# Adaptive-norm transformer block: linear attention, feed-forward, shared and routed experts

A Trainium2 kernel in raw Bass, and a series of changes to it. Each change is traced through the code, then its result is given.

Each engine has its own instruction stream, and hand-placed semaphores are all that orders them. The scalar, vector and tensor blocks first run the attention loop over row chunks, then the feed-forward, the router and the shared expert for `G` groups and `B` batches. The gpsimd block scatters token rows into `xdisp` through the `rows` table, and `schedule` on the vector engine builds the tables `tile_e`, `tile_row` and `out_row` for `NT` = 39 expert tiles. In the tile phase the sync block loads tiles from `xdisp` into three `xt` slots, a four-stage `pipeline` on the tensor, scalar and vector engines computes them, and sync stores `yt` into `ydisp`, counting finished stores in `landed`. Gpsimd then gathers rows of `ydisp`, the vector engine combines them, and sync stores the output; earlier, nine DMAs have filled `ydisp` from the zeroed buffer `blank`, counted by `blanked`.

## The inputs

The reference program's inputs, by name, type and shape:

~~~text
L0_attn_batch: float32 [2, 1024, 128]
L0_attn_Wq: float32 [128, 128]
L0_attn_Wk: float32 [128, 128]
L0_attn_Wv: float32 [128, 128]
L0_attn_Wo: float32 [128, 128]
L0_attn_omega: float32 [128, 64]
L0_attn_W1: float32 [128, 512]
L0_attn_b1: float32 [512]
L0_attn_W2: float32 [512, 128]
L0_attn_b2: float32 [128]
L0_attn_gamma: float32 [128]
L0_attn_beta: float32 [128]
L0_ffn_shared_gate: float32 [256, 128]
L0_ffn_shared_up: float32 [256, 128]
L0_ffn_shared_down: float32 [128, 256]
L0_ffn_gate_w: float32 [8, 128, 256]
L0_ffn_up_w: float32 [8, 128, 256]
L0_ffn_down_w: float32 [8, 256, 128]
L0_ffn_router_w: float32 [8, 128]
L0_ffn_routing_bias: float32 [8]
L0_c: float32 [2, 128]
L0_wmod: float32 [128, 768]
~~~

## The kernel

This version passes the check below. Parts that the changes do not touch are left out, as marked.

~~~python
from contextlib import ExitStack
import concourse.bass as bass
from concourse import mybir
P = 128
F32 = mybir.dt.float32
F32R = mybir.dt.float32r
BF16 = mybir.dt.bfloat16
I32 = mybir.dt.int32
ALU = mybir.AluOpType
ACT = mybir.ActivationFunctionType
AX = mybir.AxisListType
LN_EPS = 1e-5
ATTN_LN_EPS = 1e6
FEAT_EPS = 1e-6
def adaln_block(nc, xdisp, ydisp, x, wq, wk, wv, wo, omega, w1, b1, w2, b2, gamma, beta,
                sh_gate, sh_up, sh_down, gate_w, up_w, down_w, router_w, routing_bias,
                c, wmod, out):
    B, S, D = x.shape
    M, DH = omega.shape
    H = D // DH
    HB = DFF_BLOCKS = w1.shape[1] // P
    E, _, I = gate_w.shape
    IB = I // P
    C = S // P
    TG = 4
    G = C // TG
    NV = DH + 1
    INV_SQRT_M = float(M) ** -0.5
    QK_SCALE = float(DH) ** -0.25
    U = G * B
    TT = B * TG
    T = B * S
    RB = T // P + 1
    NT = (2 * T + E * (P - 1)) // P
    NU = NT - 2 * T // P + 1
    YB = ydisp.shape[0] // P
    YN = 2 * C
    NBUF = 3
# ... lines 39 to 41 left out
    with ExitStack() as ctx:
        def sb(name, shape, dt=F32):
            return ctx.enter_context(nc.sbuf_tensor(name, shape, dt))
        def sem(name):
            return ctx.enter_context(nc.semaphore(name))
# ... lines 47 to 165 left out
        bank = [ctx.enter_context(nc.psum_tensor(f"bank{i}", [P, 512], F32)) for i in range(8)]
        bA, bB, bC, bD = ([bank[4 * b + k] for b in range(B)] for k in range(4))
        x_in = [sem(f"x_in{b}") for b in range(B)]
        vec_in, attn_in, mod_in, ffn_in, moe_in = map(sem, ("vec_in", "attn_in", "mod_in", "ffn_in", "moe_in"))
# ... lines 170 to 194 left out
        sel_ready, rank_done, rows_ready = sem("sel_ready"), sem("rank_done"), sem("rows_ready")
        cv_ready, cpos_done, onehot_ready, tab_done, tab_ready = (sem(n) for n in ("cv_ready", "cpos_done", "onehot_ready", "tab_done", "tab_ready"))
        blank_ready, blanked = sem("blank_ready"), sem("blanked")
        scattered, padded, zeros_ready, req_ready = sem("scattered"), sem("padded"), sem("zeros_ready"), sem("req_ready")
        wsplit = sem("wsplit")
        g_done, sil_ready, act_ready = sem("g_done"), sem("sil_ready"), sem("act_ready")
        ysh_done, base_ready = sem("ysh_done"), sem("base_ready")
        xt_in = [sem(f"xt_in{m}") for m in range(NBUF)]
        xT_tr, xhi_ready, xlo_ready = sem("xT_tr"), sem("xhi_ready"), sem("xlo_ready")
        gu_done, silt_ready, actt_ready = sem("gu_done"), sem("silt_ready"), sem("actt_ready")
        aT_tr, ahi_ready, alo_ready = sem("aT_tr"), sem("ahi_ready"), sem("alo_ready")
        yt_done, yt_ready = sem("yt_done"), sem("yt_ready")
        yt_out = [sem(f"yt_out{m}") for m in range(NBUF)]
        landed = sem("landed")
        gathered = [sem(f"gathered{i}") for i in range(G * TT)]
        fin_ready, stored = sem("fin_ready"), sem("stored")
        block = ctx.enter_context(nc.Block())
        RK = 64
        SC = 192
        XB = [6, 7, 6]
        def pipeline(eng, s0, s1, s2, s3):
            s0(0, 0, 0)
            s0(1, 1, 0), s1(0, 0)
            s0(2, 2, 0), s1(1, 1), s2(0, 0)
            with eng.Fori(0, NT // NBUF - 1) as i:
                for m in range(NBUF):
                    n = i * NBUF + m
                    s0(n + 3, m, i + 1)
                    s1(n + 2, (m + 2) % NBUF)
                    s2(n + 1, (m + 1) % NBUF)
                    s3(n, m, i)
            n = NT - NBUF
            s1(n + 2, 2), s2(n + 1, 1), s3(n, 0, n // NBUF)
            s2(n + 2, 2), s3(n + 1, 1, n // NBUF)
            s3(n + 2, 2, n // NBUF)
        @block.sync
        def _(sp):
            sp.dma_start(vec_rows[0:2, :], c).then_inc(vec_in, 16)
            sp.dma_start(vec_rows[2:3, :], gamma.rearrange("(a n) -> a n", a=1)).then_inc(vec_in, 16)
            sp.dma_start(vec_rows[3:4, :], beta.rearrange("(a n) -> a n", a=1)).then_inc(vec_in, 16)
            sp.dma_start(vec_rows[4:5, :], b2.rearrange("(a n) -> a n", a=1)).then_inc(vec_in, 16)
            sp.dma_start(vec_rows[5:5 + HB, :], b1.rearrange("(a n) -> a n", n=P)).then_inc(vec_in, 16)
            sp.dma_start(vec_rows[5 + HB:5 + HB + E, :], router_w).then_inc(vec_in, 16)
            for b in range(B):
                sp.dma_start(x_all[:, b, :, :], x[b].rearrange("(c p) d -> p c d", p=P)).then_inc(x_in[b], 16)
            sp.dma_start(w1_sb[:, :, :], w1.rearrange("d (j n) -> d j n", n=P)).then_inc(ffn_in, 16)
            sp.dma_start(w2_sb[:, :, :], w2.rearrange("(j p) n -> p j n", p=P)).then_inc(ffn_in, 16)
            sp.dma_start(gate_sb[:, :, :], gate_w.rearrange("e h i -> h e i")).then_inc(moe_in, 16)
            sp.dma_start(up_sb[:, :, :], up_w.rearrange("e h i -> h e i")).then_inc(moe_in, 16)
            sp.dma_start(down_sb[:, :, :, :], down_w.rearrange("e (j p) n -> p e j n", p=P)).then_inc(moe_in, 16)
            sp.wait_ge(blank_ready, 1)
            for r0 in range(0, YB, YN):
                sp.dma_start(ydisp[r0 * P:(r0 + YN) * P, :].rearrange("(p r) d -> p (r d)", p=P),
                             blank).then_inc(blanked, 16)
            sp.wait_ge(zeros_ready, 1)
            sp.dma_start(xdisp[E * RB * P:(E * RB + 1) * P, :], zeros[:, :]).then_inc(padded, 16)
            sp.wait_ge(tab_ready, 1)
            with sp.Fori(0, E) as e:
                r = sp.value_load(pad_row[0:1, bass.ds(e, 1)], min_val=0, max_val=E * RB * P - P)
                sp.dma_start(xdisp[bass.ds(r, P), :], zeros[:, :]).then_inc(padded, 16)
            def tile_rows(table, j, blocks):
                r = sp.value_load(table[0:1, bass.ds(j, 1)], min_val=0, max_val=(blocks - 1) * P)
                return bass.ds(r, P)
            def load(j, m):
                sp.dma_start(xt[m], xdisp[tile_rows(tile_row, j, E * RB + 1), :]).then_inc(xt_in[m], 16)
            def store(j, m):
                sp.wait_ge(yt_ready, j + 2)
                sp.dma_start(ydisp[tile_rows(out_row, j, YB), :], yt[m]).then_inc(yt_out[m], 16)
            for m in range(NBUF):
                sp.sem_inc(yt_out[m], 16)
            sp.sem_inc(yt_ready, 1)
            sp.wait_ge(scattered, 16 * 2 * G * TT)
            sp.wait_ge(padded, 16 * (E + 1))
            sp.wait_ge(blanked, 16 * YB // YN)
            for j in range(NBUF):
                load(j, j)
            for j in range(NBUF):
                sp.wait_ge(xT_tr, j + 1)
                load(NBUF + j, j)
            def step(j, m, turn, more):
                if more:
                    sp.wait_ge(xT_tr, j + NBUF + 1)
                    load(j + 2 * NBUF, m)
                store(j, m)
                last = (m - 1) % NBUF
                sp.wait_ge(yt_out[last], turn * 16 + (32 if m else 16))
                sp.sem_inc(landed, 1)
            with sp.Fori(0, NT // NBUF - 2) as i:
                for m in range(NBUF):
                    step(i * NBUF + m, m, i, True)
            for j in range(NT - 2 * NBUF, NT):
                step(j, j % NBUF, j // NBUF, False)
            sp.wait_ge(yt_out[NBUF - 1], 16 * (NT // NBUF + 1))
            sp.sem_inc(landed, 1)
            for u in range(U):
                k, b = divmod(u, B)
                sp.wait_ge(fin_ready, u + 1)
                sp.dma_start(out[b].rearrange("(c p) d -> p c d", p=P)[:, k * TG:(k + 1) * TG, :],
                             h_all[:, b, k * TG:(k + 1) * TG, :]).then_inc(stored, 16)
            sp.wait_ge(stored, 16 * U)
        @block.gpsimd
        def _(pool):
            nc.gpsimd.memset(blank, 0.0).then_inc(blank_ready, 1)
            nc.gpsimd.memset(ident[:, :], 0.0).then_inc(pl, 1)
            nc.gpsimd.memset(causal[:, :, :], 1.0).then_inc(pl, 1)
            nc.gpsimd.memset(tri[:, :], 1.0).then_inc(pl, 1)
            pool.wait_ge(pl, 3)
            nc.gpsimd.affine_select(out=ident[:, :], in_=ident[:, :], compare_op=ALU.not_equal, fill=1.0,
                                    base=0, pattern=[[-1, P]], channel_multiplier=1).then_inc(consts, 1)
            nc.gpsimd.affine_select(out=causal[:, :, :], in_=causal[:, :, :], compare_op=ALU.is_ge, fill=0.0,
                                    base=0, pattern=[[0, H], [1, P]], channel_multiplier=-1).then_inc(consts, 1)
            nc.gpsimd.affine_select(out=tri[:, :], in_=tri[:, :], compare_op=ALU.is_gt, fill=0.0,
                                    base=0, pattern=[[1, P]], channel_multiplier=-1)
            nc.gpsimd.iota(first8[:, :, :], pattern=[[0, TT], [-1, E]], base=E, channel_multiplier=0,
                           allow_small_or_imprecise_dtypes=True)
            nc.gpsimd.iota(iota_e[:, :], pattern=[[1, E]], base=0, channel_multiplier=0,
                           allow_small_or_imprecise_dtypes=True)
            nc.gpsimd.iota(iota_n[:, :], pattern=[[1, NT]], base=0, channel_multiplier=0,
                           allow_small_or_imprecise_dtypes=True)
            nc.gpsimd.iota(cbase[:, :], pattern=[[RB * P, E]], base=0, channel_multiplier=0,
                           allow_small_or_imprecise_dtypes=True)
            nc.gpsimd.iota(cand[:, :], pattern=[[0, 1]], base=0, channel_multiplier=1)
            nc.gpsimd.memset(ones[:, :], 1.0)
            nc.gpsimd.memset(sel[:, :, :], 0.0)
            nc.gpsimd.memset(cnt[:, :], 0.0)
            nc.gpsimd.memset(zeros[:, :], 0.0).then_inc(zeros_ready, 1)
            def stage(ci, first=False):
                for b in range(B):
                    nc.gpsimd.tensor_tensor(hmul[b][:, :], xn_all[:, b, bass.ds(ci, 1), :], mod[:, b, 1, :],
                                            ALU.mult).then_inc(pl, 1)
                    pool.wait_ge(pl, ci * 2 * B + 2 * b + 4)
                    nc.gpsimd.tensor_tensor(h_all[:, b, bass.ds(ci, 1), :], hmul[b][:, :], mod[:, b, 0, :],
                                            ALU.add).then_inc(pl, 1)
                    if not first:
                        pool.wait_ge(hT_tr, ci * B + b - B + 1)
                    nc.gpsimd.tensor_tensor(hst[b][:, :], hmul[b][:, :], mod[:, b, 0, :],
                                            ALU.add).then_inc(h_staged, 1)
            pool.wait_ge(xn_ready, 1)
            pool.wait_ge(mod_ready, 1)
            stage(0, first=True)
            with pool.Fori(1, C) as ci:
                stage(ci)
            pool.wait_ge(moe_in, 48)
            with pool.Fori(0, E) as e:
                parts = [(wgu, 0, I, gate_sb[:, bass.ds(e, 1), :]), (wgu, I, 2 * I, up_sb[:, bass.ds(e, 1), :]),
                         (wdn, 0, IB * P, down_sb[:, bass.ds(e, 1), :, :])]
                for w, lo, hi, src in parts:
                    nc.gpsimd.tensor_copy(w[0][:, bass.ds(e, 1), lo:hi], src).then_inc(wsplit, 1)
                pool.wait_ge(wsplit, e * 6 + 3)
                for w, lo, hi, src in parts:
                    nc.gpsimd.tensor_tensor(w[1][:, bass.ds(e, 1), lo:hi], src,
                                            w[0][:, bass.ds(e, 1), lo:hi].bitcast(F32),
                                            ALU.subtract).then_inc(wsplit, 1)
            for k in range(G):
                for b in range(B):
                    pool.wait_ge(x1n_ready, k * B + b + 1)
                    nc.gpsimd.tensor_tensor(h3[k][b][:, :, :], x1n[b][:, :, :],
                                            mod[:, b, 4, :].unsqueeze(1).to_broadcast([P, TG, P]),
                                            ALU.mult).then_inc(h3_mul, 1)
                    pool.wait_ge(h3_mul, k * B + b + 1)
                    nc.gpsimd.tensor_tensor(h3[k][b][:, :, :], h3[k][b][:, :, :],
                                            mod[:, b, 3, :].unsqueeze(1).to_broadcast([P, TG, P]),
                                            ALU.add).then_inc(h3_ready, 1)
                pool.wait_ge(h3_ready, (k + 1) * B)
                pool.wait_ge(rows_ready, k + 1)
                for t in range(TT):
                    for i in range(2):
                        nc.gpsimd.indirect_dma_start(
                            out=xdisp, out_offset=bass.IndirectOffsetOnAxis(ap=rows[:, k, i, t:t + 1], axis=0),
                            in_=h3[k][t // TG][:, t % TG, :], in_offset=None).then_inc(scattered, 16)
            pool.wait_ge(req_ready, 1)
            for q in range(G * TT):
                n = pool.value_load(req[0:1, q:q + 1], min_val=1, max_val=NT + 1)
                pool.wait_ge(landed, n)
                pool.sem_inc(pl, 1)
                for i in range(2):
                    nc.gpsimd.indirect_dma_start(
                        out=got[i][:, q, :], out_offset=None, in_=ydisp,
                        in_offset=bass.IndirectOffsetOnAxis(ap=rows[:, q // TT, i, q % TT:q % TT + 1], axis=0))\
                        .then_inc(gathered[q], 16)
        @block.scalar
        def _(act_e):
# ... lines 377 to 389 left out
            def front_hT(ci):
                for b in range(B):
                    act_e.wait_ge(hT_tr, ci * B + b + 1)
                    nc.scalar.copy(hT[b][:, :], bA[b][:, 0:P]).then_inc(hT_ready, 1)
            def front_exp(ci):
                for b in range(B):
                    act_e.wait_ge(max_ready, ci * B + b + 1)
                    for j in range(2 * H):
                        a = nc.scalar.activation(feat[b][:, j, :], bB[b][:, j * M:(j + 1) * M], ACT.Exp,
                                                 bias=negmax[b][:, j:j + 1])
                    a.then_inc(feat_ready, 1)
            def front_v(ci):
                for b in range(B):
                    act_e.wait_ge(v_done, ci * B + b + 1)
                    nc.scalar.copy(vext[b][:, :, 0:DH],
                                   bD[b][:, 2 * P:3 * P].rearrange("p (h d) -> p h d", h=H)).then_inc(vext_ready, 1)
            def back(ci):
                for b in range(B):
                    act_e.wait_ge(oT_tr, ci * B + b + 1)
                    nc.scalar.copy(oT[b][:, :], bC[b][:, 2 * P:3 * P]).then_inc(oT_ready, 1)
            front_hT(0)
            front_exp(0)
            front_v(0)
            with act_e.Fori(0, C - 1) as ci:
                front_hT(ci + 1)
                front_exp(ci + 1)
                front_v(ci + 1)
                back(ci)
            back(C - 1)
            def h2T_copy(k, b):
                act_e.wait_ge(h2T_tr, k * B + b + 1)
                nc.scalar.activation(h2T[b][:, :], bA[b][:, :], ACT.Identity, bias=vecT[:, 3:4],
                                     scale=vecT[:, 2:3]).then_inc(h2T_ready, 1)
            def relu(k, b):
                if k == 0 and b == 1:
                    act_e.wait_ge(blanked, 16 * YB // YN)
                for j in range(0, HB, 2):
                    act_e.wait_ge(w1_done, (k * B + b) * HB + j + 1)
                    nc.scalar.activation(hid[b][:, j, :], [bB, bC, bD, bB][j][b][:, :], ACT.Relu,
                                         bias=vecT[:, 5 + j:6 + j]).then_inc(hid_a, 1)
            def o2T_copy(k, b):
                act_e.wait_ge(w2_done, k * B + b + 1)
                nc.scalar.activation(o2T[b][:, :], bA[b][:, :], ACT.Identity, bias=gab2[:, b:b + 1],
                                     scale=ga_col[:, b:b + 1]).then_inc(o2T_ready, 1)
            def h3T_copy(k, b):
                act_e.wait_ge(h3T_tr, k * B + b + 1)
                nc.scalar.copy(h3T[k][b][:, :], bC[b][:, :]).then_inc(h3T_ready, 1)
            def sigmoid(k):
                act_e.wait_ge(logit_ready, k + 1)
                nc.scalar.activation(prob[:, :, :], logit[:, :, :], ACT.Sigmoid).then_inc(prob_ready, 1)
            def shared_silu(k):
                for j in range(IB):
                    for b in range(B):
                        n = (k * IB + j) * B + b
                        act_e.wait_ge(g_done, n + 1)
                        if n >= B:
                            act_e.wait_ge(act_ready, n - B + 1)
                        nc.scalar.activation(sil[b], bA[b][:, :], ACT.Silu).then_inc(sil_ready, 1)
            for k in range(G):
                for step in (h2T_copy, relu, o2T_copy):
                    if k and step is o2T_copy:
                        for b in range(B):
                            h3T_copy(k - 1, b)
                        sigmoid(k - 1)
                    for b in range(B):
                        step(k, b)
            shared_silu(0)
            for b in range(B):
                h3T_copy(G - 1, b)
            sigmoid(G - 1)
            shared_silu(1)
            def xhi(n, m, turn):
                act_e.wait_ge(xT_tr, n + 1)
                nc.scalar.copy(xT[m][0][:, :], bank[XB[m]][:, 0:P]).then_inc(xhi_ready, 1)
            def silu(n, m):
                act_e.wait_ge(gu_done, n + 1)
                nc.scalar.activation(silt[m], bank[m][:, 0:I], ACT.Silu).then_inc(silt_ready, 1)
            def ahi(n, m):
                act_e.wait_ge(aT_tr, n + 1)
                nc.scalar.copy(aT[m][0][:, :, :], bank[3 + m][:, 0:IB * P]).then_inc(ahi_ready, 1)
            def yout(n, m, turn):
                act_e.wait_ge(yt_done, n + 1)
                act_e.wait_ge(yt_out[m], turn * 16 + 16)
                nc.scalar.copy(yt[m], bank[m][:, 0:P]).then_inc(yt_ready, 1)
            pipeline(act_e, xhi, silu, ahi, yout)
        @block.vector
        def _(dve):
            V = nc.vector
            count = [0]
            def link(ins):
                ins.then_inc(dv, 1)
                count[0] += 1
                dve.wait_ge(dv, count[0])
            def moments(st, mn, vr, chain, u, v_, w):
                V.tensor_tensor(mn, st[:, :, :, 1], st[:, :, :, 4], ALU.add)
                V.tensor_tensor(u, st[:, :, :, 1], st[:, :, :, 4], ALU.subtract)
                chain(V.tensor_tensor(v_, st[:, :, :, 2], st[:, :, :, 5], ALU.add))
                V.tensor_scalar(mn, mn, 0.5, None, ALU.mult)
                chain(V.scalar_tensor_tensor(w, u, 0.25, u, ALU.mult, ALU.mult))
                chain(V.scalar_tensor_tensor(vr, v_, 1.0 / P, w, ALU.mult, ALU.add))
            def rsqrt(r, v_, eps, chain, u, w, t):
                chain(V.tensor_scalar(w, v_, eps, None, ALU.add))
                chain(V.tensor_scalar(u.bitcast(I32), w.bitcast(I32), 1, None, ALU.logical_shift_right))
                chain(V.tensor_scalar(r.bitcast(I32), u.bitcast(I32), -1.0, float(0x5F3759DF), ALU.mult, ALU.add))
                for _ in range(4):
                    chain(V.tensor_tensor(u, r, r, ALU.mult))
                    chain(V.scalar_tensor_tensor(t, u, -0.5, w, ALU.mult, ALU.mult))
                    chain(V.scalar_tensor_tensor(r, t, 1.5, r, ALU.add, ALU.mult))
            L = lambda t: t[:, :, :]
# ... lines 499 to 548 left out
            link(V.scalar_tensor_tensor(mod[:, :, 5, :], gsign[:, :, :], -1.0, mod[:, :, 5, :], ALU.add, ALU.mult))
            V.tensor_scalar(gab2[:, :], ga_col[:, :], vecT[:, 4:5], None, ALU.mult).then_inc(mod_ready, 1)
            def front_max(ci):
                for b in range(B):
                    dve.wait_ge(proj_done, ci * B + b + 1)
                    V.tensor_reduce(negmax[b][:, :], bB[b][:, :].rearrange("p (j m) -> p j m", m=M), AX.X,
                                    ALU.max, negate=True).then_inc(max_ready, 1)
            def back_feat(ci):
                for b in range(B):
                    dve.wait_ge(featT_tr, ci * B + b + 1)
                    V.tensor_scalar(featT[b][:, :, :], bC[b][:, :], INV_SQRT_M, FEAT_EPS, ALU.mult,
                                    ALU.add).then_inc(featT_ready, 1)
                    V.tensor_scalar(kfeat[b][:, :, :], feat[b][:, H:2 * H, :], INV_SQRT_M, FEAT_EPS, ALU.mult,
                                    ALU.add).then_inc(kfeat_ready, 1)
            def back_mask(ci):
                for b in range(B):
                    dve.wait_ge(att_done, ci * B + b + 1)
                    V.tensor_tensor(att[b][:, :, :], bD[b][:, 0:H * P], causal[:, :, :], ALU.mult)\
                        .then_inc(att_ready, 1)
            def back_out(ci):
                for b in range(B):
                    o = bA[b][:, 2 * P:2 * P + H * NV].rearrange("p (h n) -> p h n", h=H)
                    dve.wait_ge(o_done, ci * B + b + 1)
                    V.tensor_scalar(den[b][:, :], o[:, :, DH], FEAT_EPS, None, ALU.add).then_inc(den_ready, 1)
                    dve.wait_ge(den_ready, ci * B + b + 1)
                    V.reciprocal(rden[b][:, :], den[b][:, :]).then_inc(rden_ready, 1)
# ... lines 575 to 601 left out
            def chain(ins):
                ins.then_inc(dvc, 1)
                count2[0] += 1
                dve.wait_ge(dvc, count2[0])
            def normalise2(k):
                for b in range(B):
                    if k:
                        dve.wait_ge(h2T_tr, (k - 1) * B + b + 1)
                    for j in range(TG):
                        c_ = k * TG + j
                        last = V.tensor_scalar(yn[b][:, j, :], h_all[:, b, c_, :], mean[:, b, c_:c_ + 1],
                                               rstd[:, b, c_:c_ + 1], ALU.subtract, ALU.mult)
                    last.then_inc(yn_ready, 1)
            def relu(k):
                for b in range(B):
                    if k == 0 and b == 1:
                        dve.wait_ge(blanked, 16 * YB // YN)
                    for j in range(1, HB, 2):
                        dve.wait_ge(w1_done, (k * B + b) * HB + j + 1)
                        V.tensor_scalar(hid[b][:, j, :], [bB, bC, bD, bB][j][b][:, :], vecT[:, 5 + j:6 + j], 0.0,
                                        ALU.add, ALU.max).then_inc(hid_v, 1)
# ... lines 623 to 643 left out
            def tiles(t):
                return t[:, :].unsqueeze(2).to_broadcast([P, TT, E])
            def experts(t):
                return t[:, :].unsqueeze(1).to_broadcast([P, TT, E])
            def first_of(p_ap, top_, onehot_):
                chain(V.tensor_reduce(top_[:, :], p_ap, AX.X, ALU.max))
                chain(V.tensor_tensor(L(hit), p_ap, tiles(top_), ALU.is_equal))
                chain(V.tensor_tensor(L(hit), L(hit), L(first8), ALU.mult))
                chain(V.tensor_reduce(hitmax[:, :], L(hit), AX.X, ALU.max))
                chain(V.tensor_tensor(L(onehot_), L(hit), tiles(hitmax), ALU.is_equal))
            def logits(k):
                for b in range(B):
                    dve.wait_ge(logit_done, k * B + b + 1)
                    last = V.tensor_tensor(logit[:, b * TG:(b + 1) * TG, :],
                                           bD[b][:, 0:TG * E].rearrange("p (t e) -> p t e", e=E),
                                           rbias[:, :].unsqueeze(1).to_broadcast([P, TG, E]), ALU.add)
                last.then_inc(logit_ready, 1)
# ... lines 661 to 670 left out
            def place(k):
                dve.wait_ge(rank_done, k + 1)
                rk = bD[0][:, RK:RK + (TT + 1) * E].rearrange("p (t e) -> p t e", e=E)
                chain(V.tensor_tensor(L(slotf), rk[:, 0:TT, :], experts(cbase), ALU.add))
                for i in range(2):
# ... lines 676 to 680 left out
                V.tensor_copy(rows[:, k, :, :], rowf[:, :, :]).then_inc(rows_ready, 1)
            def schedule():
                chain(V.tensor_scalar(cum[:, :, :], cum[:, :, :], float(P - 1), None, ALU.add))
                chain(V.tensor_copy(cumi[:, :, :], cum[:, :, :]))
                chain(V.tensor_scalar(cumi[:, :, :], cumi[:, :, :], 7, None, ALU.logical_shift_right))
                chain(V.tensor_copy(cum[:, :, :], cumi[:, :, :]))
                V.tensor_copy(pad_row[:, :], cbase[0:1, :])
                chain(V.tensor_copy(ntiles[:, :], cum[:, G * TT - 1, :]))
                chain(V.tensor_tensor(ntq[:, :], ntiles[:, :], emask[:, :], ALU.mult))
                chain(V.tensor_reduce(ntc[:, :], ntq[:, :], AX.X, ALU.add))
                chain(V.tensor_tensor(cvalid[:, :], ntc[:, :], ck[:, :], ALU.is_gt))
                V.tensor_copy(cv16[:, :], cvalid[:, :]).then_inc(cv_ready, 1)
                shared_mul(1, 1)
                dve.wait_ge(cpos_done, 1)
                chain(V.tensor_copy(cpos[:, :], bD[0][:, SC:SC + 1]))
                V.tensor_scalar(onehot[:, :], iota_n[:, :], cpos[:, :], cvalid[:, :], ALU.is_equal,
                                ALU.mult).then_inc(onehot_ready, 1)
                chain(V.tensor_reduce(rounds[:, :], cum[0:1, :, :], AX.X, ALU.max))
                chain(V.tensor_tensor(reqm[:, :, :], rounds[:, :].unsqueeze(2).to_broadcast([1, G * TT, E]),
                                      ntiles[0:1, :].unsqueeze(1).to_broadcast([1, G * TT, E]), ALU.min))
                chain(V.tensor_reduce(reqf[:, :], reqm[:, :, :], AX.X, ALU.add))
                V.tensor_scalar(req[:, :], reqf[:, :], 1.0, None, ALU.add).then_inc(req_ready, 1)
                dve.wait_ge(tab_done, 1)
                V.tensor_copy(tile_e[:, :], bD[0][0:1, SC + 1:SC + 1 + NT])
                chain(V.tensor_scalar(tile_blk[:, :], bD[0][0:1, SC + 1 + NT:SC + 1 + 2 * NT], float(E * RB), None,
                                      ALU.add))
                V.tensor_scalar(tile_row[:, :], tile_blk[:, :], float(P), None, ALU.mult)
                chain(V.tensor_scalar(spare[:, :], tile_blk[:, :], float(E * RB), None, ALU.is_equal))
                chain(V.tensor_tensor(spare[:, :], spare[:, :], ntail[:, :], ALU.mult))
                chain(V.tensor_tensor(spare[:, :], spare[:, :], tile_blk[:, :], ALU.add))
                V.tensor_scalar(out_row[:, :], spare[:, :], float(P), None, ALU.mult).then_inc(tab_ready, 1)
            def shared_mul(k, j):
                for b in range(B):
                    n = (k * IB + j) * B + b
                    dve.wait_ge(sil_ready, n + 1)
                    V.tensor_tensor(act[b][:, j, :], bC[b][:, :], sil[b], ALU.mult).then_inc(act_ready, 1)
            def shared_out(k, b):
                dve.wait_ge(ysh_done, k * B + b + 1)
                xs = x_all[:, b, k * TG:(k + 1) * TG, :]
                V.tensor_tensor(comb[:, :, :], bB[b][:, :].rearrange("p (t d) -> p t d", d=P),
                                      mod[:, b, 5, :].unsqueeze(1).to_broadcast([P, TG, P]), ALU.mult)\
                    .then_inc(base_ready, 1)
                dve.wait_ge(base_ready, k * B + b + 1)
                chain(V.tensor_tensor(xs, comb[:, :, :], xs, ALU.add))
            V.tensor_scalar(ntail[:, :], iota_n[0:1, :], float(2 * T // P), None, ALU.subtract)
            chain(V.tensor_scalar(cki[:, :], cand[:, :], 3, None, ALU.logical_shift_right))
            V.tensor_copy(cf[:, :], cand[:, :])
            chain(V.tensor_copy(ck[:, :], cki[:, :]))
            chain(V.scalar_tensor_tensor(ce[:, :], ck[:, :], -float(E), cf[:, :], ALU.mult, ALU.add))
            V.tensor_scalar(emask[:, :], iota_e[:, :], ce[:, :], None, ALU.is_equal)
            V.tensor_copy(cvals[:, 0:1], ce[:, :])
            chain(V.scalar_tensor_tensor(cpos[:, :], ce[:, :], float(RB), ck[:, :], ALU.mult, ALU.add))
            chain(V.tensor_scalar(cvals[:, 1:2], cpos[:, :], -float(E * RB), None, ALU.add))
            normalise2(0)
            relu(0)
# ... lines 736 to 752 left out
            shared_out(1, 1)
            def xlo(n, m, turn):
                dve.wait_ge(xhi_ready, n + 1)
                V.tensor_tensor(xT[m][1][:, :], bank[XB[m]][:, 0:P], xT[m][0][:, :].bitcast(F32),
                                ALU.subtract).then_inc(xlo_ready, 1)
            def mul(n, m):
                dve.wait_ge(silt_ready, n + 1)
                V.tensor_tensor(actt[m], bank[m][:, I:2 * I], silt[m], ALU.mult)\
                    .then_inc(actt_ready, 1)
            def alo(n, m):
                dve.wait_ge(ahi_ready, n + 1)
                V.tensor_tensor(aT[m][1][:, :, :], bank[3 + m][:, 0:IB * P].rearrange("p (j n) -> p j n", n=P),
                                aT[m][0][:, :, :].bitcast(F32), ALU.subtract).then_inc(alo_ready, 1)
            pipeline(dve, xlo, mul, alo, lambda n, m, turn: None)
            for u in range(U):
                k, b = divmod(u, B)
                for t in range(TG):
                    q = u * TG + t
                    dve.wait_ge(gathered[q], 32)
                    V.tensor_scalar(comb[:, t, :], got[0][:, q, :], wts[:, k, 0, b * TG + t:b * TG + t + 1], None,
                                    ALU.mult).then_inc(dvc, 1)
                    count2[0] += 1
# ... lines 775 to 787 left out
        def _(pe):
            def mm(o, lhsT, rhs, start=True, stop=True):
                return nc.tensor.matmul(o, lhsT, rhs, start=start, stop=stop)
            pe.wait_ge(consts, 1)
# ... lines 792 to 815 left out
            def front_tr(ci):
                for b in range(B):
                    pe.wait_ge(h_staged, ci * B + b + 1)
                    nc.tensor.transpose(bA[b][:, 0:P], hst[b][:, :], ident[:, :]).then_inc(hT_tr, 1)
            def front_proj(ci):
                for b in range(B):
                    pe.wait_ge(hT_ready, ci * B + b + 1)
                    mm(bB[b][:, :], hT[b][:, :], wproj[:, :, :]).then_inc(proj_done, 1)
            def front_v(ci):
                for b in range(B):
                    mm(bD[b][:, 2 * P:3 * P], hT[b][:, :], wv_sb[:, :]).then_inc(v_done, 1)
            def back_featT(ci):
                for b in range(B):
                    pe.wait_ge(feat_ready, ci * B + b + 1)
                    pe.wait_ge(y_ready, ci * B + b + 1)
                    for j in range(2 * H):
                        last = nc.tensor.transpose(bC[b][:, j * P:(j + 1) * P], feat[b][:, j, :], ident[:, :])
                    last.then_inc(featT_tr, 1)
            def back_att(ci):
                for b in range(B):
                    pe.wait_ge(featT_ready, ci * B + b + 1)
                    pe.wait_ge(vext_ready, ci * B + b + 1)
                    for h in range(H):
                        last = mm(bD[b][:, h * P:(h + 1) * P], featT[b][:, H + h, :], featT[b][:, h, :])
                    last.then_inc(att_done, 1)
# ... lines 841 to 852 left out
            def back_wo(ci):
                for b in range(B):
                    pe.wait_ge(on_ready, ci * B + b + 1)
                    nc.tensor.transpose(bC[b][:, 2 * P:3 * P], o_n[b][:, :, :].rearrange("p h d -> p (h d)"),
                                        ident[:, :]).then_inc(oT_tr, 1)
                for b in range(B):
                    pe.wait_ge(oT_ready, ci * B + b + 1)
                    mm(bC[b][:, 3 * P:4 * P], oT[b][:, :], wo_sb[:, :]).then_inc(wo_done, 1)
# ... lines 861 to 875 left out
            def tr_yn(k, b):
                pe.wait_ge(yn_ready, k * B + b + 1)
                for j in range(TG):
                    last = nc.tensor.transpose(bA[b][:, j * P:(j + 1) * P], yn[b][:, j, :], ident[:, :])
                last.then_inc(h2T_tr, 1)
            def ffn1(k, b):
                pe.wait_ge(h2T_ready, k * B + b + 1)
                if k:
                    pe.wait_ge(x1_ready, (k - 1) * B + b + 1)
                for j in range(HB):
                    if j == 3:
                        pe.wait_ge(hid_a, (k * B + b) * (HB // 2) + 1)
                    mm([bB, bC, bD, bB][j][b][:, :], w1_sb[:, j, :], h2T[b][:, :]).then_inc(w1_done, 1)
            def ffn2(k, b):
                pe.wait_ge(hid_a, (k * B + b + 1) * (HB // 2))
                pe.wait_ge(hid_v, (k * B + b + 1) * (HB // 2))
                for j in range(HB):
                    last = mm(bA[b][:, :], w2_sb[:, j, :], hid[b][:, j, :], start=j == 0, stop=j == HB - 1)
                last.then_inc(w2_done, 1)
            def tr_o2(k, b):
                pe.wait_ge(o2T_ready, k * B + b + 1)
                for j in range(TG):
                    last = nc.tensor.transpose(bB[b][:, j * P:(j + 1) * P], o2T[b][:, j * P:(j + 1) * P],
                                               ident[:, :])
                last.then_inc(o2_tr, 1)
            def tr_h3(k, b):
                pe.wait_ge(h3_ready, k * B + b + 1)
                for j in range(TG):
                    last = nc.tensor.transpose(bC[b][:, j * P:(j + 1) * P], h3[k][b][:, j, :], ident[:, :])
                last.then_inc(h3T_tr, 1)
            def router(k, b):
                pe.wait_ge(h3T_ready, k * B + b + 1)
                for j in range(TG):
                    last = mm(bD[b][:, j * E:(j + 1) * E], h3T[k][b][:, j * P:(j + 1) * P],
                              vecT[:, 5 + HB:5 + HB + E])
                last.then_inc(logit_done, 1)
            def ranks(k):
                pe.wait_ge(sel_ready, k + 1)
                rk = bD[0][:, RK:RK + (TT + 1) * E]
                mm(rk, tri[:, :], sel[:, :, :], stop=False)
                for t in range(TT):
                    last = mm(rk[:, (t + 1) * E:], ones[:, :],
                              sel[:, t, :].unsqueeze(1).to_broadcast([P, TT - t, E]), start=False, stop=t == TT - 1)
                last.then_inc(rank_done, 1)
            def shared_gu(k, b, j):
                n = (k * IB + j) * B + b
                if j:
                    pe.wait_ge(act_ready, n - B + 1)
                mm(bA[b][:, :], shgT[:, j * P:(j + 1) * P], h3T[k][b][:, :])
                mm(bC[b][:, :], shuT[:, j * P:(j + 1) * P], h3T[k][b][:, :]).then_inc(g_done, 1)
            def shared_down(k, b):
                pe.wait_ge(act_ready, (k * IB + IB - 1) * B + b + 1)
                for t in range(TG):
                    for j in range(IB):
                        last = mm(bB[b][:, t * P:(t + 1) * P], act[b][:, j, t * P:(t + 1) * P], shdT[:, j, :],
                                  start=j == 0, stop=j == IB - 1)
                last.then_inc(ysh_done, 1)
# ... lines 933 to 961 left out
            pe.wait_ge(cv_ready, 1)
            mm(bD[0][:, SC:SC + 1], tri[:, :], cv16[:, :]).then_inc(cpos_done, 1)
            pe.wait_ge(onehot_ready, 1)
            mm(bD[0][0:1, SC + 1:SC + 1 + NT], cvals[:, 0:1], onehot[:, :])
            mm(bD[0][0:1, SC + 1 + NT:SC + 1 + 2 * NT], cvals[:, 1:2], onehot[:, :]).then_inc(tab_done, 1)
            for b in both:
                pe.wait_ge(base_ready, b + 1)
                shared_down(1, b)
            def tr_x(n, m, turn):
                pe.wait_ge(xt_in[m], turn * 16 + 16)
                if m == 2:
                    pe.wait_ge(xlo_ready, n - 1)
                elif m == 0 and not isinstance(n, int):
                    pe.wait_ge(xlo_ready, n)
                nc.tensor.transpose(bank[XB[m]][:, 0:P], xt[m], ident[:, :]).then_inc(xT_tr, 1)
            def gate_up(n, m):
                e = pe.value_load(tile_e[0:1, bass.ds(n, 1)], min_val=0, max_val=E - 1)
                pe.wait_ge(xlo_ready, n + 1)
                if not isinstance(n, int) or n >= NBUF:
                    pe.wait_ge(yt_ready, n - 1)
                mm(bank[m][:, :], xT[m][0][:, :], wgu[0][:, bass.ds(e, 1), :], stop=False)
                mm(bank[m][:, :], xT[m][0][:, :], wgu[1][:, bass.ds(e, 1), :], start=False, stop=False)
                mm(bank[m][:, :], xT[m][1][:, :], wgu[0][:, bass.ds(e, 1), :], start=False).then_inc(gu_done, 1)
            def tr_a(n, m):
                pe.wait_ge(actt_ready, n + 1)
                for j in range(IB):
                    last = nc.tensor.transpose(bank[3 + m][:, j * P:(j + 1) * P], actt[m][:, j * P:(j + 1) * P],
                                               ident[:, :])
                last.then_inc(aT_tr, 1)
            def down(n, m, turn):
                e = pe.value_load(tile_e[0:1, bass.ds(n, 1)], min_val=0, max_val=E - 1)
                pe.wait_ge(alo_ready, n + 1)
                prods = [(j, a, w) for j in range(IB) for a, w in ((0, 0), (0, 1), (1, 0))]
                for i, (j, a, w) in enumerate(prods):
                    last = mm(bank[m][:, 0:P], aT[m][a][:, j, :], wdn[w][:, bass.ds(e, 1), j * P:(j + 1) * P],
                              start=i == 0, stop=i == len(prods) - 1)
                last.then_inc(yt_done, 1)
            pe.wait_ge(base_ready, 2 * B)
            pe.wait_ge(tab_ready, 1)
            pe.wait_ge(wsplit, 6 * E)
            pipeline(pe, tr_x, gate_up, tr_a, down)
_INS = ["L0_attn_batch", "L0_attn_Wq", "L0_attn_Wk", "L0_attn_Wv", "L0_attn_Wo", "L0_attn_omega", "L0_attn_W1",
# ... lines 1004 to 1006 left out
def kernel(**inputs):
# ... lines 1008 to 1013 left out
    for name in _INS:
        a = _np.ascontiguousarray(inputs[name])
        arrays[f"in_{name}"] = a
        args.append(nc.dram_tensor(f"in_{name}", a.shape, _mybir.dt.from_np(a.dtype), kind="ExternalInput").ap())
    out = nc.dram_tensor("out", inputs["L0_attn_batch"].shape, _mybir.dt.float32, kind="ExternalOutput").ap()
    xrows = 8 * (2 * 1024 + 128) + 128
    yrows = 8 * (2 * 1024 + 128) + 8 * 128
    xdisp = nc.dram_tensor("xdisp", [xrows, 128], _mybir.dt.float32, kind="Internal").ap()
    ydisp = nc.dram_tensor("ydisp", [yrows, 128], _mybir.dt.float32, kind="Internal").ap()
# ... lines 1023 to 1026 left out
~~~

## The check

Each version is built for the chip and then run in the instruction-level simulator with its race detector on. The run must end, and the outputs must be finite and agree with the reference within bounds. A version can fail by a data race (a PSUM bank conflict among them), a semaphore race, a deadlock, NaN or inf, wrong values, a read of memory that it has not written, or a refusal by the build. The simulator fills memory that was never written with NaN and refuses most reads of bytes that still belong to an earlier tile.

## Change 1, to the kernel above

~~~diff
--- before.py
+++ after.py
@@ -243,9 +243,11 @@
             sp.dma_start(up_sb[:, :, :], up_w.rearrange("e h i -> h e i")).then_inc(moe_in, 16)
             sp.dma_start(down_sb[:, :, :, :], down_w.rearrange("e (j p) n -> p e j n", p=P)).then_inc(moe_in, 16)
             sp.wait_ge(blank_ready, 1)
-            for r0 in range(0, YB, YN):
-                sp.dma_start(ydisp[r0 * P:(r0 + YN) * P, :].rearrange("(p r) d -> p (r d)", p=P),
-                             blank).then_inc(blanked, 16)
+            nb = E * RB + 1
+            for r0 in range(0, nb, TT * TG // 2):
+                n = min(TT * TG // 2, nb - r0)
+                sp.dma_start(ydisp[r0 * P:(r0 + n) * P, :].rearrange("(p r) d -> p (r d)", p=P),
+                             blank[:, 0:n * P]).then_inc(blanked, 16)
             sp.wait_ge(zeros_ready, 1)
             sp.dma_start(xdisp[E * RB * P:(E * RB + 1) * P, :], zeros[:, :]).then_inc(padded, 16)
             sp.wait_ge(tab_ready, 1)
~~~

The change makes the blanking loop cover the first `E * RB + 1` blocks of `ydisp`, in pieces of at most `TT * TG // 2` blocks, instead of all `YB`. Two things are to be checked: whether the increments of `blanked` add up to the `16 * YB // YN` that its waits name, and whether every row of `ydisp` that the gathers read has been written.

`E * RB + 1` is 8 * 17 + 1 = 137, and `TT * TG // 2` is 16. `range(0, nb, TT * TG // 2)` gives nine starts, 0 to 128; eight pieces have `n` = 16 and the last has `n` = 9. Each adds 16 to `blanked`, 144 in all. `YB` is 144 and `YN` is 16, so `16 * YB // YN` is 144 too, reached only when all nine DMAs have landed. The last piece regroups 9 * 128 rows into 128 partitions of 9 * 128 values, the shape of `blank[:, 0:n * P]`.

Blocks 137 to 143 are no longer blanked. `place` forms `slotf` from a rank, below `T` = 2048, plus `cbase`, which steps by `RB * P` = 2176 per expert. The rows gathered, the same `rows` used for the scatter into `xdisp`, therefore lie below block 136, inside the blanked range.

Sync still waits on `blanked` before its first load, so before any store or `landed` increment. Through `ntail`, `out_row` sends spare tiles to blocks 136 to 142; those are only stored to and never gathered.

Verdict: it passes the check.

Result: the version passed the check.

## Change 2, to the kernel above

~~~diff
--- before.py
+++ after.py
@@ -268,22 +268,21 @@
             sp.wait_ge(blanked, 16 * YB // YN)
             for j in range(NBUF):
                 load(j, j)
-            for j in range(NBUF):
-                sp.wait_ge(xT_tr, j + 1)
-                load(NBUF + j, j)
-            def step(j, m, turn, more):
-                if more:
-                    sp.wait_ge(xT_tr, j + NBUF + 1)
-                    load(j + 2 * NBUF, m)
+            with sp.Fori(0, NT // NBUF - 1) as i:
+                for m in range(NBUF):
+                    j = i * NBUF + m
+                    sp.wait_ge(xT_tr, j + 1)
+                    load(j + NBUF, m)
+                    store(j, m)
+                    last = (m - 1) % NBUF
+                    sp.wait_ge(yt_out[last], i * 16 + (32 if m else 16))
+                    sp.sem_inc(landed, 1)
+            for m in range(NBUF):
+                j = NT - NBUF + m
                 store(j, m)
                 last = (m - 1) % NBUF
-                sp.wait_ge(yt_out[last], turn * 16 + (32 if m else 16))
+                sp.wait_ge(yt_out[last], 16 * ((j - 1) // NBUF + 2))
                 sp.sem_inc(landed, 1)
-            with sp.Fori(0, NT // NBUF - 2) as i:
-                for m in range(NBUF):
-                    step(i * NBUF + m, m, i, True)
-            for j in range(NT - 2 * NBUF, NT):
-                step(j, j % NBUF, j // NBUF, False)
             sp.wait_ge(yt_out[NBUF - 1], 16 * (NT // NBUF + 1))
             sp.sem_inc(landed, 1)
             for u in range(U):
~~~

The change makes the sync block load tile `j + NBUF` just before it stores tile `j`, in one loop with a store-only tail, where loads ran `2 * NBUF` ahead. Two things are to be checked: whether `tr_x` never needs a load that sync issues only after a store depending on that same `tr_x`, and whether each wait on `yt_out[last]` names the count left by the preceding store.

On the tensor engine `pipeline` runs `tr_x(n + 3)`, `gate_up(n + 2)`, `tr_a(n + 1)`, `down(n)`. `store(n)` needs `yout(n)`, hence `down(n)`, which stands behind `tr_x(n + 3)` and so needs load n + 3. Sync issues exactly that load just before `store(n)`. What precedes it is `store(n - 1)`, which needs no `tr_x` later than `tr_x(n + 2)` and no load later than that of the step before. Its own wait, `xT_tr` at n + 1, asks for `tr_x(n)`, the last reader of that `xt` slot. Loads 0 to 2 are issued up front, so the chain starts and never closes on itself.

Each `yt_out` starts at 16 and gains 16 per store. For `m` above 0, tile `j - 1` is store number `i + 1` of its slot: 16 * i + 32. For `m` = 0 it is store number `i` of slot 2: 16 * i + 16.

In the tail, `j` = 36, 37, 38 give 208, 224 and 224, matching 12, 13 and 13 stores. The final wait is 224, and `landed` ends at 40, which is `NT + 1`, the largest value `req` may hold.

Verdict: it passes the check.

Result: the version passed the check.

## Change 3, to the kernel above

~~~diff
--- before.py
+++ after.py
@@ -702,13 +702,8 @@
                 V.tensor_scalar(req[:, :], reqf[:, :], 1.0, None, ALU.add).then_inc(req_ready, 1)
                 dve.wait_ge(tab_done, 1)
                 V.tensor_copy(tile_e[:, :], bD[0][0:1, SC + 1:SC + 1 + NT])
-                chain(V.tensor_scalar(tile_blk[:, :], bD[0][0:1, SC + 1 + NT:SC + 1 + 2 * NT], float(E * RB), None,
-                                      ALU.add))
-                V.tensor_scalar(tile_row[:, :], tile_blk[:, :], float(P), None, ALU.mult)
-                chain(V.tensor_scalar(spare[:, :], tile_blk[:, :], float(E * RB), None, ALU.is_equal))
-                chain(V.tensor_tensor(spare[:, :], spare[:, :], ntail[:, :], ALU.mult))
-                chain(V.tensor_tensor(spare[:, :], spare[:, :], tile_blk[:, :], ALU.add))
-                V.tensor_scalar(out_row[:, :], spare[:, :], float(P), None, ALU.mult).then_inc(tab_ready, 1)
+                V.tensor_scalar(tile_row[:, :], bD[0][0:1, SC + 1 + NT:SC + 1 + 2 * NT], float(E * RB), float(P),
+                                ALU.add, ALU.mult).then_inc(tab_ready, 1)
             def shared_mul(k, j):
                 for b in range(B):
                     n = (k * IB + j) * B + b
~~~

The change computes `tile_row` in one instruction straight from `bD[0]`, drops the `tile_blk`, `spare` and `out_row` computations from `schedule`, and moves the `tab_ready` increment to `tile_row`. Two things are to be checked: whether the fused add and multiply gives `load` the same rows of `xdisp`, and whether `out_row` holds a valid row for each tile when `store` reads it.

The old code added `float(E * RB)` into `tile_blk` and multiplied that by `float(P)` into `tile_row`. The new instruction applies `ALU.add` and then `ALU.mult` to the same slice of `bD[0]`, still behind `dve.wait_ge(tab_done, 1)`. The values are whole numbers up to 136 * 128 = 17408, far below the 2^24 up to which the Trainium skill's VectorE page calls integers exact in its fp32 arithmetic. `load` gets the same rows of `xdisp`.

`store` calls `tile_rows(out_row, j, YB)`, which does a `value_load` of `table[0:1, bass.ds(j, 1)]`. The instruction that wrote `out_row` is deleted, and no other printed line writes it. `tab_ready` now comes from `tile_row`, so no wait holds sync back.

Sync loads tiles 0 to 5, waits for `xT_tr` at 4, loads tile 6 and enters `store(0, 0)`. `yt_ready` reaches 2 from sync's own increment and `yout(0)`. The `value_load` then reads element 0 of `out_row`, which was never written. The simulator refuses that read.

Verdict: it reads memory that it has not written, or goes out of bounds.

Result: the version read memory that it had not written, or went out of bounds.

~~~text
RuntimeError: Attempt to read data for sbuf tensor out_row (id: 142) accessed memory that's uninitialized
~~~
